# A change to a kernel

A Trainium2 kernel in raw Bass. Each change is traced through the code before it is run; then its result is given, and at the end why.

## The inputs

From the reference program:

~~~python
kernel_name = 'mk_adj_resnorm_d4_adj_r2_ca4e2f'
~~~

The reference program's inputs, by name, type and shape:

~~~text
x: float32 [1354, 256]
adj: float32 [1354, 1354]
L0_gnn_weight: float32 [256, 256]
L1_gnn_W_sa: float32 [256, 256]
L1_gnn_a_sa: float32 [1, 512]
L1_gnn_W_gcnb: float32 [256, 256]
L1_gnn_b_gcnb: float32 [256]
L1_gnn_Wa: float32 [1, 512]
L1_gnn_ba: float32 [1]
L1_gnn_Wb: float32 [1, 512]
L1_gnn_bb: float32 [1]
L2_gnn_W: float32 [256, 256]
L2_gnn_b: float32 [256]
L3_gnn_W_stack: float32 [2, 256, 512]
~~~

## The kernel

This version passes the check below. Parts that the changes do not touch are left out, as marked.

~~~python
from contextlib import ExitStack
import concourse.bass as bass
from concourse import mybir
F32 = mybir.dt.float32
BF16 = mybir.dt.bfloat16
F32R = mybir.dt.float32r
ALU = mybir.AluOpType
ACT = mybir.ActivationFunctionType
AX = mybir.AxisListType
P = 128
BANK = 512
LN_EPS = 1e-5
ATTN_EPS = 1e-5
SLOPE = 0.01
# ... lines 15 to 17 left out
        self.sem = sem
class Own:
    def __init__(self, eng, sem):
        self.eng, self.sem, self.n = eng, sem, 0
# ... lines 22 to 25 left out
    def link(self, ins):
        self.eng.wait_ge(self.sem, self.mark(ins))
def gnn_stack(nc, x, adj, w0, w_sa, a_sa, w_gcn, b_gcn, wa, ba, wb, bb, w2, b2, w3, out):
    N, D = x.shape
    T = -(-N // P)
    FULL = N // P
    TAIL = N - FULL * P
    NP = T * P
    KD = D // P
    assert D == 2 * P and T - FULL == 1 and w3.shape[0] == 2
    CH = [(c, min(c + BANK, N)) for c in range(0, N, BANK)]
    NC = len(CH)
    EB = BANK // P
    BANKS_T = -(-T // EB)
    RING = 4
# ... lines 41 to 51 stand in the diff
        return g * EB, min(g * EB + EB, T)
    ctx = ExitStack()
    with ctx:
# ... lines 55 to 57 left out
        def sem(name):
            return Count(ctx.enter_context(nc.semaphore(name)))
        adjT = sb("adjT", [P, T, NP])
        x_all = sb("x_all", [P, T, D])
        xs = sb("xs", [P, 2, D])
        vbuf = sb("vbuf", [P, 4, D])
        ident = sb("ident", [P, P])
        identb = sb("identb", [P, P], BF16)
        ones = sb("ones", [P, P])
# ... lines 67 to 76 left out
        es = early("es", 8 * BANK, [P, 2, BANK])
        W2 = sb("W2", [P, KD, D])
        W2_base = nc.sbuf_base - KD * D * 4
        W3 = sb("W3", [P, 2, KD, 2 * D])
# ... lines 81 to 102 left out
        rden = sb("rden", [P, G, EB])
# ... lines 104 to 107 left out
        LONG = NP * 4
        SLOT = T * D * 4
        FEAT = -(-T * 2 * (D + 2) * 4 // 32) * 32
        at_e, at_z = 0, FEAT
        at_h, at_x, at_p = at_z + SLOT, at_z + 2 * SLOT, at_z + 3 * SLOT
        at_n = at_p + SLOT
        at_s = at_n + LONG
        at_m = at_s + LONG
# ... lines 116 to 120 left out
        def at(name, offset, shape, dt=F32):
            return nc.alloc_sbuf_tensor_at(name, shape, dt, offset=base + offset)
# ... lines 123 to 141 left out
        cT = at("cT", at_h, [P, KD, NP])
        xb = at("xb", at_x, [P, T, D])
        xp5 = at("xp5", at_p, [P, T, D])
        nslb = at("nslb", at_n, [P, NP])
        esumb = at("esumb", at_s, [P, NP])
        mask_at = [at_m + b * LONG for b in range(3)] + [at_n, at_g, at_s]
        maskT = [at(f"maskT{b}", o, [P, NP], F32R) for b, o in enumerate(mask_at)]
        signs = at("signs", at_g, [P, 2, NP], BF16)
        M3 = at("M3", at_w, [P, 2, KD, D])
        W3T = at("W3T", at_e + 3 * LONG + 8 * D, [P, 2, KD, D])
# ... lines 152 to 161 stand in the diff
        def bankb(b):
            return psum[:, b, :].bitcast(BF16)
        adj_in = [sem("adj_in_0"), sem("adj_in_1"), sem("adj_in_2")]
# ... lines 165 to 178 left out
        class Norm:
            def __init__(s, n):
                s.var_ready, s.rstd_ready, s.x_ready = sem(n + "_var_ready"), sem(n + "_rstd_ready"), sem(n + "_x_ready")
        NA, NB, NM = Norm("binary"), Norm("attn"), Norm("mean")
# ... lines 183 to 196 left out
        class Ready:
            xT_ready, proj_ready = sem("mean_xT_ready"), sem("mean_proj_ready")
        C = Ready
        q_done, qT_ready, s_done, st_ready, rm_step = sem("q_done"), sem("qT_ready"), sem("s_done"), sem("st_ready"), sem("rm_step")
        max_turned, negmax_ready, dgm_ready, max_ready = (
# ... lines 202 to 207 stand in the diff
        NG = Norm("gat")
        block = ctx.enter_context(nc.Block())
        def chunk(g):
# ... lines 211 to 217 stand in the diff
        def tiles_to(g):
            return sum(len(tiles(n)) for n in range(g))
        @block.sync
        def _(sp):
# ... lines 222 to 226 left out
            for g in range(BANKS_T):
                t0, t1 = grp(g)
                t1 = min(t1, FULL)
                sp.dma_start(x_all[:, t0:t1, :], x[t0 * P:t1 * P, :].rearrange("(t p) d -> p t d", p=P)).then_inc(x_in[g].sem, 16)
            sp.wait_ge(pads_zero.sem, 1)
            sp.dma_start(x_all[0:64, FULL, :], x[FULL * P:FULL * P + 64, :]).then_inc(x_in[BANKS_T - 1].sem, 16)
            sp.dma_start(x_all[64:TAIL, FULL, :], x[FULL * P + 64:N, :]).then_inc(x_in[BANKS_T - 1].sem, 16)
# ... lines 234 to 238 left out
            sp.dma_start(adj_rows[64:TAIL, b, 0:N], adj[FULL * P + 64:N, :]).then_inc(adj_in_tail.sem, 16)
            sp.dma_start(W2[:, :, :], w2.rearrange("(k p) n -> p k n", p=P)).then_inc(late_in.sem, 16)
            for l in range(2):
                sp.dma_start(W3[:, l, :, :], w3[l].rearrange("(k p) n -> p k n", p=P)).then_inc(late_in.sem, 16)
# ... lines 243 to 259 left out
        def _(pool):
            nc.gpsimd.memset(ident[:, :], 0.0).then_inc(pool_chain.sem, 1)
# ... lines 262 to 281 left out
            def rsqrt(nm, i):
                r = kk(i)
                pool.wait_ge(nm.var_ready.sem, i + 1)
                nc.gpsimd.tensor_tensor(rstd[0:r, i % 4, :], veps[0:r, i % 4, :], nhalf[0:r, :], ALU.pow)\
                    .then_inc(nm.rstd_ready.sem, 1)
            for i in range(T):
                rsqrt(NA, i)
            for i in range(T):
                r = kk(i)
                pool.wait_ge(NA.x_ready.sem, T)
                nc.gpsimd.tensor_scalar(xp5[0:r, i, :], x_all[0:r, i, :], 0.5, 1.0, ALU.add, ALU.mult).then_inc(xp5_ready.sem, 1)
# ... lines 293 to 306 left out
            def add_bias2(i):
                r = kk(i)
                pool.wait_ge(b2_scaled.sem, i + 1)
                nc.gpsimd.tensor_tensor(bias2[0:r, i, :], bias2[0:r, i, :], x_all[0:r, i, :], ALU.add).then_inc(xb2_ready.sem, 1)
# ... lines 311 to 316 left out
            def add_probs(g, j):
# ... lines 318 to 320 left out
                if j == 0:
                    if g >= 2:
                        pool.wait_ge(gat_den.sem, g - 1)
                    nc.gpsimd.tensor_copy(e, buf(g)[:, 0, 0:w]).then_inc(es_added.sem, 1)
                else:
                    pool.wait_ge(es_added.sem, g * T + j)
                    nc.gpsimd.tensor_tensor(es[0:r, g % 2, 0:w], es[0:r, g % 2, 0:w], buf(g)[0:r, j, 0:w], ALU.add)\
                        .then_inc(es_added.sem, 1)
            for g in range(G - 2):
                for j in range(T):
# ... lines 331 to 345 stand in the diff
            own = Own(act, act_own.sem)
            act.dma_start(w0n[:, :, :], w0.rearrange("(k p) d -> p k d", p=P)).then_inc(w0_in.sem, 16)
            def adj_evac(i):
                if i >= PARTS:
                    act.wait_ge(agga_done.sem, i - PARTS + 1)
                for g in range(BANKS_T):
                    k0, k1 = grp(g)
                    act.wait_ge(adjT_turned.sem, i * BANKS_T + g + 1)
                    src = bank((i % 2) * BANKS_T + g, 0, (k1 - k0) * P).rearrange("p (k n) -> p k n", n=P)
                    nc.scalar.activation(adjT[:, k0:k1, i * P:(i + 1) * P], src, ACT.Copy)
                    nc.scalar.activation(hi[:, i % PARTS, k0:k1, :], src, ACT.Copy).then_inc(adjT_banks_read.sem, 1)
# ... lines 357 to 360 left out
            nc.scalar.activation(w0T[:, :, :], bankb(7)[:, 0:KD * D].rearrange("p (k n) -> p k n", k=KD),
                                 ACT.Copy).then_inc(w0T_ready.sem, 1)
            for g in range(BANKS_T):
                t0, t1 = grp(g)
                act.wait_ge(pos_ps.sem, g + 1)
                nc.scalar.activation(posT[:, :, t0 * P:t1 * P],
                                     bankb(3 + g).rearrange("p (k n) -> p k n", k=KD)[:, :, 0:(t1 - t0) * P],
                                     ACT.Copy).then_inc(posT_ready.sem, 1)
            for i in range(1, T):
                adj_evac(i)
            def degree(n, rows, src, dst):
                act.wait_ge(act_own.sem, own.mark(nc.scalar.activation(signs[0:rows, n % 2, 0:N], src, ACT.Sign)))
# ... lines 373 to 421 left out
            def w3T_evac(l):
                if l == 1:
                    act.wait_ge(m3_ps.sem, 1)
                for half in range(2):
                    act.wait_ge(w3_turned.sem, 2 * l + half + 1)
                    nc.scalar.activation(W3T[:, half, :, :], bank(half).rearrange("p (k n) -> p k n", k=KD),
                                         ACT.Copy).then_inc(w3T_ready.sem, 1)
            def m3_evac(l):
                act.wait_ge(m3_ps.sem, l + 1)
                nc.scalar.activation(M3[:, l, :, :], bank(2).rearrange("p (k n) -> p k n", k=KD),
                                     ACT.Copy).then_inc(m3_ready.sem, 1)
            def gate(i):
                r = kk(i)
                act.wait_ge(gate_in.sem, i + 1)
                nc.scalar.activation(vbuf[0:r, i % 4, :], vbuf[0:r, i % 4, :], ACT.Tanh, scale=0.5).then_inc(gate_ready.sem, 1)
            def high_half(i):
                r = kk(i)
                act.wait_ge(NB.x_ready.sem, i + 1)
                nc.scalar.activation(xhl[0:r, i, 0, :], x_all[0:r, i, :], ACT.Copy).then_inc(xh_ready.sem, 1)
            def scale_b2(i):
# ... lines 442 to 445 left out
                nc.scalar.activation(bias2[0:r, i, :], b2b[0:r, :], ACT.Copy, scale=brow[0:r, i:i + 1]).then_inc(b2_scaled.sem, 1)
# ... lines 447 to 457 left out
            for c, (c0, c1) in enumerate(CH):
                for m in range(KD):
                    act.wait_ge(c_done.sem, c * KD + m + 1)
                    nc.scalar.activation(cT[:, m, c0:c1], bank(c * KD + m, 0, c1 - c0), ACT.Copy).then_inc(cT_ready.sem, 1)
            def xT_evac(i):
                r = kk(i)
                act.wait_ge(c_turned.sem, i + 1)
                nc.scalar.activation(xT[0][:, :, i * P:i * P + r], bank(2 + i % 2, 0, KD * P)
                                     .rearrange("p (k n) -> p k n", k=KD)[:, :, 0:r], ACT.Copy).then_inc(C.xT_ready.sem, 1)
            def wh_evac(i):
                r = kk(i)
                act.wait_ge(wh_done.sem, i + 1)
                nc.scalar.activation(Wh[0][0:r, i, :], psum[0:r, 5, 0:D], ACT.Copy).then_inc(C.proj_ready.sem, 1)
            def q_evac(g):
# ... lines 472 to 484 stand in the diff
                if g >= 1:
                    act.wait_ge(max_ready.sem, g)
                for n, i in enumerate(tiles(g)):
                    r = kk(i)
                    nc.scalar.activation(dg[0:r, n, :], ident[0:r, :], ACT.Copy, scale=negmax[0:r, n:n + 1]).then_inc(dgm_ready.sem, 1)
            def exp_probs(g, j):
                r, w = kk(j), chunk(g)[2]
                act.wait_ge(sub_done.sem, g * T + j + 1)
                nc.scalar.activation(buf(g)[0:r, j, 0:w], buf(g)[0:r, j, 0:w], ACT.Exp).then_inc(prob_ready.sem, 1)
# ... lines 494 to 500 stand in the diff
                    act.wait_ge(rden_spread.sem, g)
                for n, i in enumerate(tiles(g)):
                    r = kk(i)
                    nc.scalar.activation(dgd[0:r, n, :], ident[0:r, :], ACT.Copy, scale=rden[0:r, g, n:n + 1]).then_inc(dgd_ready.sem, 1)
            def rdb_evac(g):
                w = chunk(g)[2]
                act.wait_ge(rden_spread.sem, g + 1)
                if g >= 1:
                    act.wait_ge(gat_read.sem, g)
# ... lines 510 to 517 stand in the diff
                if s >= 1:
                    wh_evac(s - 1)
                if s == 6:
                    q_evac(0)
                if s >= 7:
                    st_copy(0, s - 7)
# ... lines 524 to 608 stand in the diff
            own.link(nc.vector.memset(x_all[:, FULL, :], 0.0))
            nc.vector.memset(adj_rows[:, :, N:NP], 0.0).then_inc(pads_zero.sem, 1)
# ... lines 611 to 613 left out
            own.link(nc.vector.memset(Ub[:, :, :, :], 0.0))
            dve.wait_ge(w0_in.sem, 16)
            own.link(nc.vector.tensor_scalar(w0neg[:, :, :], w0n[:, :, :], 0.0, None, ALU.is_lt))
# ... lines 617 to 626 left out
            def positive(g):
                t0, t1 = grp(g)
                dve.wait_ge(x_in[g].sem, 48 if g == BANKS_T - 1 else 16)
                nc.vector.tensor_scalar(pos[:, t0:t1, :], x_all[:, t0:t1, :], 0.0, None, ALU.is_gt).then_inc(pos_ready.sem, 1)
# ... lines 631 to 651 left out
            def norm_stats(nm, i, v):
                r = kk(i)
                own.link(nc.vector.bn_stats(stats[0:r, i % 4, :], v))
                nc.vector.memset(idle[:, :], 0.0)
                own.link(nc.vector.bn_aggr(mv[0:r, i % 4, :], stats[0:r, i % 4, :]))
                nc.vector.tensor_scalar(veps[0:r, i % 4, :], mv[0:r, i % 4, 1:2], LN_EPS, None, ALU.add).then_inc(nm.var_ready.sem, 1)
# ... lines 658 to 797 left out
            def run_max(g, j):
                r, w, n = kk(j), chunk(g)[2], g * T + j
                m, src = rm[0:r, g % 2, 0:w], psum[0:r, SB[n % 3], 0:w]
                dve.wait_ge(s_done.sem, n + 1)
                if j == 0:
                    if g >= 2:
                        dve.wait_ge(max_turned.sem, g - 1)
                    nc.vector.tensor_copy(m, src).then_inc(rm_step.sem, 1)
                else:
                    dve.wait_ge(rm_step.sem, n)
                    nc.vector.tensor_tensor(m, src, m, ALU.max).then_inc(rm_step.sem, 1)
            def max_reduce(g):
                dve.wait_ge(max_turned.sem, g + 1)
                if g >= 1:
                    dve.wait_ge(dgm_ready.sem, tiles_to(g))
                whole = [i for i in tiles(g) if kk(i) == P]
                last = nc.vector.tensor_reduce(negmax[:, 0:len(whole)], bank(6, 0, len(whole) * P).rearrange("p (t n) -> p t n", n=P),
                                               AX.X, ALU.max, negate=True)
                if len(whole) < len(tiles(g)):
                    n = len(whole)
                    last = nc.vector.tensor_reduce(negmax[0:TAIL, n:n + 1], psum[0:TAIL, 6, n * P:(n + 1) * P], AX.X, ALU.max, negate=True)
                last.then_inc(negmax_ready.sem, 1)
            def soft_step(g, j):
                c0, c1, w = chunk(g)
                if j < T:
                    r = kk(j)
                    if j == 0:
                        dve.wait_ge(max_ready.sem, g + 1)
                    dve.wait_ge(st_ready.sem, g * T + j + 1)
                    nc.vector.tensor_tensor(buf(g)[0:r, j, 0:w], buf(g)[0:r, j, 0:w], psum[0:r, 7, 0:w], ALU.add).then_inc(sub_done.sem, 1)
                if j >= 2:
                    r = kk(j - 2)
                    dve.wait_ge(es_added.sem, g * T + j - 1)
                    nc.vector.tensor_tensor(buf(g)[0:r, j - 2, 0:w], buf(g)[0:r, j - 2, 0:w], adjT[0:r, j - 2, c0:c1], ALU.mult)\
                        .then_inc(pt_ready.sem, 1)
            def rden_cols(g):
# ... lines 834 to 866 stand in the diff
            def finish_out(i):
                r = kk(i)
                if i >= 2:
                    dve.wait_ge(out_done[i % 2].sem, 16 * (i // 2))
                dve.wait_ge(NG.rstd_ready.sem, i + 1)
                nc.vector.tensor_scalar(xs[0:r, i % 2, :], vbuf[0:r, i % 4, :], mv[0:r, i % 4, 0:1], rstd[0:r, i % 4, :], ALU.subtract,
# ... lines 873 to 950 stand in the diff
            pe.wait_ge(ident_ready.sem, 2)
            def adj_turn(i):
# ... lines 953 to 1038 left out
            def spread_left(c):
                c0, c1 = CH[c]
# ... lines 1041 to 1160 left out
            def c_proj(i):
                r = kk(i)
                pe.wait_ge(cT_ready.sem, KD * ((i * P) // BANK + 1))
                if i == 0:
                    pe.wait_ge(gate_in.sem, T)
                if i >= 2:
                    pe.wait_ge(NM.var_ready.sem, i - 1)
# ... lines 1168 to 1171 left out
            def turn_mean(i):
                r = kk(i)
                pe.wait_ge(NM.x_ready.sem, i + 1)
                if i >= 2:
                    pe.wait_ge(C.xT_ready.sem, i - 1)
                if i == 0:
                    pe.wait_ge(cT_ready.sem, NC * KD)
# ... lines 1179 to 1181 left out
            def wh_mean(i):
                r = kk(i)
                pe.wait_ge(C.xT_ready.sem, i + 1)
                if i >= 1:
                    pe.wait_ge(C.proj_ready.sem, i)
                for k in range(KD):
                    last = nc.tensor.matmul(psum[0:r, 5, 0:D], xT[0][:, k, i * P:i * P + r], W3[:, 0, k, 0:D],
                                            start=(k == 0), stop=(k == KD - 1))
                last.then_inc(wh_done.sem, 1)
            def q_mul(g):
                l = g // NC
                c0, c1, w = chunk(g)
                if l == 0:
                    pe.wait_ge(C.xT_ready.sem, tiles(g)[-1] + 1)
                else:
                    pe.wait_ge(xT1_ready.sem, g - NC + 1)
# ... lines 1198 to 1214 stand in the diff
                l, r, n = g // NC, kk(j), g * T + j
                c0, c1, w = chunk(g)
                if j == 0:
                    pe.wait_ge(qT_ready.sem, KD * (g + 1))
                if l == 0:
                    pe.wait_ge(C.xT_ready.sem, j + 1)
                else:
# ... lines 1222 to 1227 stand in the diff
                last.then_inc(s_done.sem, 1)
            def max_turn(g):
# ... lines 1230 to 1238 stand in the diff
                last.then_inc(max_turned.sem, 1)
            def max_spread(g):
                if g >= 1:
                    pe.wait_ge(sub_done.sem, T * g)
                else:
                    pe.wait_ge(NM.var_ready.sem, T)
                for n, i in enumerate(tiles(g)):
                    r = kk(i)
                    pe.wait_ge(dgm_ready.sem, tiles_to(g) + n + 1)
                    last = nc.tensor.matmul(bank(7, n * P, n * P + r), ones[0:r, :], dg[0:r, n, 0:r], start=True, stop=True)
                last.then_inc(max_ready.sem, 1)
            def sum_t(g, j):
                r, w = kk(j), chunk(g)[2]
                pe.wait_ge(pt_ready.sem, g * T + j + 1)
                if j == 0:
                    if g >= 1:
# ... lines 1255 to 1280 stand in the diff
                    last = nc.tensor.matmul(bank(6, n * P, n * P + r), ones[0:r, :], dgd[0:r, n, 0:r], start=True, stop=True)
                last.then_inc(rden_spread.sem, 1)
            def wh1(i):
                r = kk(i)
                pe.wait_ge(xT1_ready.sem, (i * P) // BANK + 1)
# ... lines 1286 to 1318 stand in the diff
                if s < T:
                    turn_mean(s)
                if s + 4 < T:
# ... lines 1322 to 1324 left out
                if s == 6:
                    q_mul(0)
                if s >= 7:
                    s_tile(0, s - 7)
# ... lines 1329 to 1403 stand in the diff
    import numpy as _np
    import concourse.bacc as _bacc
    from concourse import mybir as _mybir
# ... lines 1407 to 1417 left out
~~~

## The check

Each version is built for the chip and then run in the instruction-level simulator with its race detector on. The run must end, and the outputs must be finite and agree with the reference within bounds. A version can fail by a data race, a semaphore race, a deadlock, NaN or inf, wrong values, a read of memory that it has not written, or a refusal by the build. The simulator fills memory that was never written with NaN and refuses most reads of bytes that still belong to an earlier tile.

## Change 1, to the kernel above

~~~diff
--- before.py
+++ after.py
@@ -41,11 +41,11 @@
     MASKS = 6
     PARTS = 3
     XW = [6, 7, 3, 4, 5, 6]
-    LATE = {2: 2, 5: 3, 8: 4}
-    RM2 = [0, 0, 0, 0, 2, 1, 2, 2, 1, 1, 1]
-    QB = [0, 5, 2, 5, 5, 5]
+    QB = [(0, 1), (2, 3), (5, 0), (0, 1), (0, 1), (2, 3)]
     SB = [0, 1, 4]
     G = 2 * NC
+    LEAD_S = 4
+    CROSS = 2 * EB
     def kk(k):
         return P if k < FULL else TAIL
     def grp(g):
@@ -152,10 +152,11 @@
         Wh = [at("Wh0", 0, [P, T, D]), at("Wh1", at_h, [P, T, D])]
         xT = [at("xT0", SLOT, [P, KD, NP]), at("xT1", at_z, [P, KD, NP])]
         QT = at("QT", at_x, [P, KD, NP])
-        ST = [at("ST0", at_p, [P, T, BANK]), at("ST1", at_m, [P, T, BANK]), at("ST2", 0, [P, T, BANK])]
+        ST = [at("ST0", at_p, [P, T, BANK]), at("ST1", at_m, [P, T, BANK])]
         rdb = nc.alloc_sbuf_tensor_at("rdb", [P, BANK], F32, offset=dots_base)
         dgd = nc.alloc_sbuf_tensor_at("dgd", [P, EB, P], F32, offset=W2_base)
-        x1n = at("x1n", at_x, [P, T, D])
+        x1n = at("x1n", 0, [P, T - CROSS, D])
+        tmp2 = at("tmp2", 4 * D * EB, [P, KD, BANK])
         psum = ctx.enter_context(nc.psum_tensor("psum", [P, 8, BANK], F32))
         def bank(b, lo_=0, hi_=BANK):
             return psum[:, b, lo_:hi_]
@@ -202,6 +203,7 @@
             sem("max_turned"), sem("negmax_ready"), sem("dgm_ready"), sem("max_ready"))
         sub_done, prob_ready, es_added, pt_ready = sem("sub_done"), sem("prob_ready"), sem("es_added"), sem("pt_ready")
         sum_done, gat_den, gat_read, xT1_ready = sem("sum_done"), sem("gat_den"), sem("gat_read"), sem("xT1_ready")
+        yT_ready, y_turned, y_read = sem("yT_ready"), sem("y_turned"), sem("y_read")
         rden_ready, dgd_ready, rden_spread, rdb_ready = sem("rden_ready"), sem("dgd_ready"), sem("rden_spread"), sem("rdb_ready")
         wh1_done, wh1_ready, x1_turned, x1n_ready, out_ready = (
             sem("wh1_done"), sem("wh1_ready"), sem("x1_turned"), sem("x1n_ready"), sem("out_ready"))
@@ -211,7 +213,7 @@
             c0, c1 = CH[g % NC]
             return c0, c1, c1 - c0
         def buf(g):
-            return ST[2] if g == G - 1 else ST[g % 2]
+            return ST[g % 2]
         def tiles(g):
             c0, c1, _ = chunk(g)
             return range(c0 // P, -(-c1 // P))
@@ -331,15 +333,13 @@
                     add_probs(g, j)
             for j in range(T):
                 add_probs(G - 2, j)
-                if j == 6:
-                    rsqrt(NG, 0)
-                if j == 9:
-                    rsqrt(NG, 1)
+                if 6 <= j < 6 + EB:
+                    rsqrt(NG, j - 6)
             for j in range(T):
                 add_probs(G - 1, j)
-                if j in LATE:
-                    rsqrt(NG, LATE[j])
-            for i in range(2 + len(LATE), T):
+                if 5 <= j < 5 + EB:
+                    rsqrt(NG, EB + j - 5)
+            for i in range(CROSS, T):
                 rsqrt(NG, i)
         @block.scalar
         def _(act):
@@ -472,13 +472,13 @@
                 c0, c1, w = chunk(g)
                 for m in range(KD):
                     act.wait_ge(q_done.sem, g * KD + m + 1)
-                    nc.scalar.activation(QT[:, m, c0:c1], bank(QB[g] + m, 0, w), ACT.Copy).then_inc(qT_ready.sem, 1)
+                    nc.scalar.activation(QT[:, m, c0:c1], bank(QB[g][m], 0, w), ACT.Copy).then_inc(qT_ready.sem, 1)
             def st_copy(g, j):
                 r, w = kk(j), chunk(g)[2]
                 n = g * T + j
                 act.wait_ge(rm_step.sem, n + 1)
                 if j == 0 and g >= 2:
-                    act.wait_ge(sum_done.sem, min(g - 1, NC))
+                    act.wait_ge(sum_done.sem, g - 1)
                 nc.scalar.activation(buf(g)[0:r, j, 0:w], psum[0:r, SB[n % 3], 0:w], ACT.Copy).then_inc(st_ready.sem, 1)
             def max_diag(g):
                 act.wait_ge(negmax_ready.sem, g + 1)
@@ -494,7 +494,7 @@
             def wh1_evac(i):
                 r = kk(i)
                 act.wait_ge(wh1_done.sem, i + 1)
-                nc.scalar.activation(Wh[1][0:r, i, :], psum[0:r, 2 + i % 2, 0:D], ACT.Copy).then_inc(wh1_ready.sem, 1)
+                nc.scalar.activation(Wh[1][0:r, i, :], bank(5, (i % 2) * D, (i % 2 + 1) * D)[0:r, :], ACT.Copy).then_inc(wh1_ready.sem, 1)
             def den_diag(g):
                 act.wait_ge(rden_ready.sem, g + 1)
                 if g >= 1:
@@ -510,8 +510,11 @@
                 nc.scalar.activation(rdb[:, 0:w], bank(6, 0, w), ACT.Copy).then_inc(rdb_ready.sem, 1)
             def x1_copy(i):
                 r = kk(i)
-                act.wait_ge(x1_turned.sem, i + 1)
-                nc.scalar.activation(x1n[0:r, i, :], psum[0:r, i % 2, 0:D], ACT.Copy).then_inc(x1n_ready.sem, 1)
+                act.wait_ge(x1_turned.sem, i - CROSS + 1)
+                if i == CROSS:
+                    act.wait_ge(sum_done.sem, NC)
+                nc.scalar.activation(x1n[0:r, i - CROSS, :], bank(5, (i % 2) * D, (i % 2 + 1) * D)[0:r, :], ACT.Copy)\
+                    .then_inc(x1n_ready.sem, 1)
             for s in range(T + 1):
                 if s < T:
                     xT_evac(s)
@@ -524,85 +527,61 @@
             for j in range(T - 6, T):
                 st_copy(0, j)
             q_evac(1)
+            max_diag(0)
             q_evac(2)
-            for j in range(3):
-                st_copy(1, j)
-            max_diag(0)
-            st_copy(1, 3)
-            st_copy(1, 4)
-            for j in range(T):
-                exp_probs(0, j)
-                if j + 5 < T:
-                    st_copy(1, j + 5)
-            max_diag(1)
-            for j in range(4):
-                exp_probs(1, j)
-            den_diag(0)
-            n = 0
-            for j in range(4, T):
-                exp_probs(1, j)
-                if j == 6:
-                    rdb_evac(0)
-                for _ in range(RM2[j]):
-                    st_copy(2, n)
-                    n += 1
-            while n < T:
-                st_copy(2, n)
-                n += 1
+            def both(g, s):
+                st_copy(g + 1, s)
+                exp_probs(g, s)
+            for g in (0, 1):
+                for s in range(T):
+                    both(g, s)
+                    if g == 1 and s == 0:
+                        den_diag(0)
+                    if g == 1 and s == 2:
+                        rdb_evac(0)
+                max_diag(g + 1)
             q_evac(3)
-            max_diag(2)
-            for j in range(T):
-                exp_probs(2, j)
-            den_diag(1)
-            st_copy(3, 0)
-            st_copy(3, 1)
-            rdb_evac(1)
-            st_copy(3, 2)
-            st_copy(3, 3)
+            for s in range(CROSS):
+                both(2, s)
+                if s == 0:
+                    den_diag(1)
+                if s == 2:
+                    rdb_evac(1)
+            for s in range(CROSS, T):
+                exp_probs(2, s)
             den_diag(2)
-            st_copy(3, 4)
-            st_copy(3, 5)
+            q_evac(4)
+            for i in range(2):
+                wh1_evac(i)
             rdb_evac(2)
-            for j in range(6, T):
+            for i in range(2, 4):
+                wh1_evac(i)
+            for j in range(CROSS, T):
                 st_copy(3, j)
-            for i in range(4):
+            for i in range(4, 6):
                 wh1_evac(i)
+            q_evac(5)
             max_diag(3)
-            for i in range(4, T):
+            for i in range(6, T):
                 wh1_evac(i)
-            for j in range(7):
-                exp_probs(3, j)
-            q_evac(4)
-            for j in range(7, T):
-                exp_probs(3, j)
-                st_copy(4, j - 7)
-            for j in range(T - 7, T):
-                st_copy(4, j)
-            q_evac(5)
-            for j in range(4):
-                st_copy(5, j)
+            for s in range(T):
+                both(3, s)
+                if s >= CROSS:
+                    x1_copy(s)
             max_diag(4)
-            for j in range(4, 7):
-                st_copy(5, j)
-            for j in range(T):
-                if j + 7 < T:
-                    st_copy(5, j + 7)
-                exp_probs(4, j)
-                if j == 4:
-                    x1_copy(0)
-                    x1_copy(1)
-                if j == 8:
-                    x1_copy(2)
-            x1_copy(3)
+            for s in range(T):
+                both(4, s)
+                if s == 0:
+                    den_diag(3)
+                if s == 2:
+                    rdb_evac(3)
             max_diag(5)
             for j in range(T):
                 exp_probs(5, j)
-                if j == 4:
-                    x1_copy(4)
-                if j == 7:
-                    x1_copy(5)
-            for i in range(6, T):
-                x1_copy(i)
+                if j == 0:
+                    den_diag(4)
+                if j == 2:
+                    rdb_evac(4)
         @block.vector
         def _(dve):
             own = Own(dve, dve_own.sem)
@@ -834,33 +813,41 @@
                 dve.wait_ge(gat_den.sem, g + 1)
                 whole = [n for n in tiles(g) if kk(n) == P]
                 n = len(whole)
-                last = nc.vector.reciprocal(rden[:, g, 0:n], bank(5, 0, n))
+                last = nc.vector.reciprocal(rden[:, g, 0:n], bank(6, 0, n))
                 if n < len(tiles(g)):
-                    last = nc.vector.reciprocal(rden[0:TAIL, g, n:n + 1], psum[0:TAIL, 5, n:n + 1])
+                    last = nc.vector.reciprocal(rden[0:TAIL, g, n:n + 1], psum[0:TAIL, 6, n:n + 1])
                 last.then_inc(rden_ready.sem, 1)
             def finish_t(g):
+                l = g // NC
                 c0, c1, w = chunk(g)
-                t = vbuf[:, :, :].rearrange("p (k a) n -> p k (a n)", k=KD)[:, :, 0:w]
+                t = (tmp2[:, :, :] if l else vbuf[:, :, :].rearrange("p (k a) n -> p k (a n)", k=KD))[:, :, 0:w]
                 dve.wait_ge(rdb_ready.sem, g + 1)
                 dve.wait_ge(sum_done.sem, g + 1)
                 nc.vector.tensor_tensor(t, psum[:, 2:4, 0:w], rdb[:, 0:w].unsqueeze(1).to_broadcast([P, KD, w]), ALU.mult)\
                     .then_inc(gat_read.sem, 1)
                 dve.wait_ge(gat_read.sem, g + 1)
-                own.link(nc.vector.tensor_tensor(t, t, xT[0][:, :, c0:c1], ALU.add))
-                nc.vector.scalar_tensor_tensor(out=xT[1][:, :, c0:c1], in0=t, scalar=SLOPE, in1=t, op0=ALU.mult, op1=ALU.max)\
-                    .then_inc(xT1_ready.sem, 1)
+                own.link(nc.vector.tensor_tensor(t, t, xT[l][:, :, c0:c1], ALU.add))
+                if l:
+                    nc.vector.scalar_tensor_tensor(out=QT[:, :, c0:c1], in0=t, scalar=SLOPE, in1=t, op0=ALU.mult, op1=ALU.max)\
+                        .then_inc(yT_ready.sem, 1)
+                else:
+                    nc.vector.scalar_tensor_tensor(out=xT[1][:, :, c0:c1], in0=t, scalar=SLOPE, in1=t, op0=ALU.mult, op1=ALU.max)\
+                        .then_inc(xT1_ready.sem, 1)
+            def finish_y(i):
+                r = kk(i)
+                v = vbuf[0:r, i % 4, :]
+                dve.wait_ge(y_turned.sem, i + 1)
+                nc.vector.tensor_tensor(v, bank(5, (i % 2) * D, (i % 2 + 1) * D)[0:r, :], x_all[0:r, i, :], ALU.add)\
+                    .then_inc(y_read.sem, 1)
+                dve.wait_ge(y_read.sem, i + 1)
+                norm_stats(NG, i, v)
             def finish_n(i):
-                r, g = kk(i), NC + (i * P) // BANK
+                r, n = kk(i), i - CROSS
                 v = vbuf[0:r, i % 4, :]
-                if i == tiles(g)[0]:
-                    rden_cols(g)
-                    dve.wait_ge(rden_ready.sem, g + 1)
-                dve.wait_ge(x1n_ready.sem, i + 1)
-                dve.wait_ge(sum_done.sem, NC + i + 1)
-                n = i - tiles(g)[0]
-                nc.vector.scalar_tensor_tensor(out=v, in0=psum[0:r, 2 + i % 2, 0:D], scalar=rden[0:r, g, n:n + 1],
-                                               in1=x1n[0:r, i, :], op0=ALU.mult, op1=ALU.add).then_inc(gat_read.sem, 1)
-                dve.wait_ge(gat_read.sem, NC + i + 1)
+                dve.wait_ge(x1n_ready.sem, n + 1)
+                dve.wait_ge(sum_done.sem, G + n)
+                own.link(nc.vector.scalar_tensor_tensor(out=v, in0=psum[0:r, SB[n], 0:D], scalar=rden[0:r, G - 1, n:n + 1],
+                                                        in1=x1n[0:r, n, :], op0=ALU.mult, op1=ALU.add))
                 own.link(nc.vector.scalar_tensor_tensor(out=v, in0=v, scalar=SLOPE, in1=v, op0=ALU.mult, op1=ALU.max))
                 own.link(nc.vector.tensor_tensor(v, v, x_all[0:r, i, :], ALU.add))
                 norm_stats(NG, i, v)
@@ -873,78 +860,62 @@
                                         ALU.mult).then_inc(out_ready.sem, 1)
             for j in range(T):
                 run_max(0, j)
-            for j in range(3):
-                run_max(1, j)
             max_reduce(0)
-            run_max(1, 3)
-            run_max(1, 4)
-            for j in range(T + 2):
-                soft_step(0, j)
-                if j + 5 < T:
-                    run_max(1, j + 5)
-            max_reduce(1)
-            for j in range(4):
-                soft_step(1, j)
-            rden_cols(0)
-            n = 0
-            for j in range(4, T + 2):
-                soft_step(1, j)
-                if j == 6:
-                    finish_t(0)
-                for _ in range(RM2[j] if j < T else 0):
-                    run_max(2, n)
-                    n += 1
-            while n < T:
-                run_max(2, n)
-                n += 1
-            max_reduce(2)
-            for j in range(T + 2):
-                soft_step(2, j)
-            rden_cols(1)
-            run_max(3, 0)
-            run_max(3, 1)
-            finish_t(1)
-            run_max(3, 2)
-            run_max(3, 3)
+            def both(g, s):
+                if s < T:
+                    run_max(g + 1, s)
+                soft_step(g, s)
+            for g in (0, 1):
+                for s in range(T + 2):
+                    both(g, s)
+                    if g == 1 and s == 0:
+                        rden_cols(0)
+                    if g == 1 and s == 2:
+                        finish_t(0)
+                max_reduce(g + 1)
+            for s in range(CROSS):
+                both(2, s)
+                if s == 0:
+                    rden_cols(1)
+                if s == 2:
+                    finish_t(1)
+            for s in range(CROSS, T + 2):
+                soft_step(2, s)
             rden_cols(2)
-            run_max(3, 4)
-            run_max(3, 5)
             finish_t(2)
-            for j in range(6, T):
+            for j in range(CROSS, T):
                 run_max(3, j)
             max_reduce(3)
-            for j in range(T + 2):
-                soft_step(3, j)
-                if j >= 7 and j < T:
-                    run_max(4, j - 7)
-            for j in range(T - 7, T):
-                run_max(4, j)
-            for j in range(4):
-                run_max(5, j)
+            for s in range(T + 2):
+                both(3, s)
             max_reduce(4)
-            for j in range(4, 7):
-                run_max(5, j)
-            for j in range(T + 2):
-                if j + 7 < T:
-                    run_max(5, j + 7)
-                soft_step(4, j)
-                if j == 6:
-                    finish_n(0)
-                if j == 7:
-                    finish_out(0)
-                if j == 9:
-                    finish_n(1)
-                if j == 10:
-                    finish_out(1)
+            for s in range(T + 2):
+                both(4, s)
+                if s == 0:
+                    rden_cols(3)
+                if s == 2:
+                    finish_t(3)
+                if 6 <= s < 6 + EB:
+                    finish_y(s - 6)
+                if 7 <= s < 7 + EB:
+                    finish_out(s - 7)
             max_reduce(5)
-            for j in range(T + 2):
-                soft_step(5, j)
-                if j in LATE:
-                    finish_n(LATE[j])
-                if j - 1 in LATE:
-                    finish_out(LATE[j - 1])
-            for i in range(2 + len(LATE), T):
-                finish_n(i)
+            for s in range(T + 2):
+                soft_step(5, s)
+                if s == 0:
+                    rden_cols(4)
+                if s == 3:
+                    finish_t(4)
+                if 5 <= s < 5 + EB:
+                    finish_y(EB + s - 5)
+                if 6 <= s < 6 + EB:
+                    finish_out(EB + s - 6)
+            rden_cols(5)
+            dve.wait_ge(rden_ready.sem, G)
+            finish_n(CROSS)
+            for i in range(CROSS, T):
+                if i + 1 < T:
+                    finish_n(i + 1)
                 finish_out(i)
         @block.tensor
         def _(pe):
@@ -1198,17 +1169,19 @@
                 if g == 0:
                     pe.wait_ge(cT_ready.sem, NC * KD)
                 if g == 1:
+                    pe.wait_ge(C.xT_ready.sem, T)
+                if g == 2:
                     pe.wait_ge(C.proj_ready.sem, T)
-                    pe.wait_ge(NM.var_ready.sem, T)
+                    pe.wait_ge(st_ready.sem, T - 1)
                 if g == 3:
-                    pe.wait_ge(rdb_ready.sem, 1)
-                if g >= 4:
-                    pe.wait_ge(rdb_ready.sem, NC)
-                    pe.wait_ge(negmax_ready.sem, 4)
-                    pe.wait_ge(qT_ready.sem, KD * g)
+                    pe.wait_ge(st_ready.sem, NC * T)
+                if g == 4:
+                    pe.wait_ge(st_ready.sem, NC * T + CROSS)
+                if g == 5:
+                    pe.wait_ge(gat_read.sem, NC)
                 for m in range(KD):
                     for k in range(KD):
-                        last = nc.tensor.matmul(bank(QB[g] + m, 0, w), M3[:, l, k, m * P:(m + 1) * P], xT[l][:, k, c0:c1],
+                        last = nc.tensor.matmul(bank(QB[g][m], 0, w), M3[:, l, k, m * P:(m + 1) * P], xT[l][:, k, c0:c1],
                                                 start=(k == 0), stop=(k == KD - 1))
                     last.then_inc(q_done.sem, 1)
             def s_tile(g, j):
@@ -1222,6 +1195,10 @@
                     pe.wait_ge(xT1_ready.sem, (j * P) // BANK + 1)
                 if n >= 3:
                     pe.wait_ge(st_ready.sem, n - 2)
+                if g == 1 and j == 1:
+                    pe.wait_ge(qT_ready.sem, KD * 3)
+                if g == 3 and j == CROSS + 1:
+                    pe.wait_ge(qT_ready.sem, KD * 5)
                 for k in range(KD):
                     last = nc.tensor.matmul(psum[0:r, SB[n % 3], 0:w], xT[l][:, k, j * P:j * P + r], QT[:, k, c0:c1],
                                             start=(k == 0), stop=(k == KD - 1))
@@ -1230,9 +1207,10 @@
                 pe.wait_ge(rm_step.sem, T * (g + 1))
                 if g >= 1:
                     pe.wait_ge(negmax_ready.sem, g)
-                pe.wait_ge(qT_ready.sem, KD * [3, 3, 4, 4, 6, 6][g])
-                if 2 <= g <= 3:
-                    pe.wait_ge(rdb_ready.sem, g - 1 if g == 2 else NC)
+                if g == 0:
+                    pe.wait_ge(NM.var_ready.sem, T)
+                if g >= 2:
+                    pe.wait_ge(rdb_ready.sem, [1, 3, 3, 4][g - 2])
                 for n, i in enumerate(tiles(g)):
                     r = kk(i)
                     last = nc.tensor.transpose(psum[0:r, 6, n * P:(n + 1) * P], rm[:, g % 2, n * P:n * P + r], ident[:, :])
@@ -1255,26 +1233,25 @@
                         pe.wait_ge(gat_read.sem, g)
                     else:
                         pe.wait_ge(C.proj_ready.sem, T)
-                        pe.wait_ge(qT_ready.sem, KD * NC)
+                        pe.wait_ge(qT_ready.sem, KD * 2)
+                    if g == NC:
+                        pe.wait_ge(qT_ready.sem, KD * G)
+                        pe.wait_ge(wh1_ready.sem, T)
                 for m in range(KD):
-                    last = nc.tensor.matmul(bank(2 + m, 0, w), Wh[0][0:r, j, m * P:(m + 1) * P], buf(g)[0:r, j, 0:w],
+                    last = nc.tensor.matmul(bank(2 + m, 0, w), Wh[g // NC][0:r, j, m * P:(m + 1) * P], buf(g)[0:r, j, 0:w],
                                             start=(j == 0), stop=(j == T - 1))
                 if j == T - 1:
                     last.then_inc(sum_done.sem, 1)
             def den(g):
                 pe.wait_ge(es_added.sem, T * (g + 1))
-                pe.wait_ge(qT_ready.sem, KD * [3, 4, 4, 6, 6, 6][g])
+                pe.wait_ge(negmax_ready.sem, [2, 3, 3, 5, 6, 6][g])
                 if g >= 1:
-                    pe.wait_ge(rden_ready.sem, g)
+                    pe.wait_ge(rdb_ready.sem, min(g, G - 1))
                 for n, i in enumerate(tiles(g)):
                     r = kk(i)
-                    last = nc.tensor.matmul(psum[0:r, 5, n:n + 1], es[:, g % 2, n * P:n * P + r], ones[:, 0:1], start=True, stop=True)
+                    last = nc.tensor.matmul(psum[0:r, 6, n:n + 1], es[:, g % 2, n * P:n * P + r], ones[:, 0:1], start=True, stop=True)
                 last.then_inc(gat_den.sem, 1)
             def spread_rden(g):
-                pe.wait_ge(negmax_ready.sem, min(g + 2, NC))
-                if g >= 1:
-                    pe.wait_ge(rdb_ready.sem, g)
-                pe.wait_ge(qT_ready.sem, KD * [3, 4, 4][g])
                 for n, i in enumerate(tiles(g)):
                     r = kk(i)
                     pe.wait_ge(dgd_ready.sem, tiles_to(g) + n + 1)
@@ -1286,33 +1263,45 @@
                 if i >= 2:
                     pe.wait_ge(wh1_ready.sem, i - 1)
                 else:
-                    pe.wait_ge(gat_read.sem, NC)
+                    pe.wait_ge(C.proj_ready.sem, T)
+                    pe.wait_ge(qT_ready.sem, KD * NC)
                 for k in range(KD):
-                    last = nc.tensor.matmul(psum[0:r, 2 + i % 2, 0:D], xT[1][:, k, i * P:i * P + r], W3[:, 1, k, 0:D],
+                    last = nc.tensor.matmul(bank(5, (i % 2) * D, (i % 2 + 1) * D)[0:r, :], xT[1][:, k, i * P:i * P + r], W3[:, 1, k, 0:D],
                                             start=(k == 0), stop=(k == KD - 1))
                 last.then_inc(wh1_done.sem, 1)
             def turn_x1(i):
                 r = kk(i)
-                pe.wait_ge(st_ready.sem, G * T)
-                if i >= 2:
-                    pe.wait_ge(x1n_ready.sem, i - 1)
+                pe.wait_ge(xT1_ready.sem, NC)
+                if i - CROSS < 2:
+                    pe.wait_ge(wh1_ready.sem, T)
+                else:
+                    pe.wait_ge(x1n_ready.sem, i - CROSS - 1)
                 for k in range(KD):
-                    last = nc.tensor.transpose(psum[0:r, i % 2, k * P:(k + 1) * P], xT[1][:, k, i * P:i * P + r], ident[:, :])
+                    last = nc.tensor.transpose(bank(5, (i % 2) * D + k * P, (i % 2) * D + (k + 1) * P)[0:r, :],
+                                               xT[1][:, k, i * P:i * P + r], ident[:, :])
                 last.then_inc(x1_turned.sem, 1)
-            def sum_n(i):
-                r, g = kk(i), NC + (i * P) // BANK
-                b = 2 + i % 2
-                n = i - tiles(g)[0]
-                pe.wait_ge(gat_read.sem, NC + max(i - 1, 0))
-                if i == 0:
-                    pe.wait_ge(wh1_ready.sem, T)
-                for j in range(T):
-                    q = kk(j)
-                    if n == 0:
-                        pe.wait_ge(pt_ready.sem, g * T + j + 1)
-                    last = nc.tensor.matmul(psum[0:r, b, 0:D], buf(g)[0:q, j, n * P:n * P + r], Wh[1][0:q, j, :],
+            def turn_y(i):
+                r = kk(i)
+                pe.wait_ge(yT_ready.sem, (i * P) // BANK + 1)
+                if i < 2:
+                    pe.wait_ge(x1n_ready.sem, T - CROSS)
+                else:
+                    pe.wait_ge(y_read.sem, i - 1)
+                for k in range(KD):
+                    last = nc.tensor.transpose(bank(5, (i % 2) * D + k * P, (i % 2) * D + (k + 1) * P)[0:r, :],
+                                               QT[:, k, i * P:i * P + r], ident[:, :])
+                last.then_inc(y_turned.sem, 1)
+            def sum_last(j):
+                q = kk(j)
+                pe.wait_ge(pt_ready.sem, (G - 1) * T + j + 1)
+                if j == 0:
+                    pe.wait_ge(st_ready.sem, G * T)
+                for n, i in enumerate(range(CROSS, T)):
+                    r = kk(i)
+                    last = nc.tensor.matmul(psum[0:r, SB[n], 0:D], buf(G - 1)[0:q, j, n * P:n * P + r], Wh[1][0:q, j, :],
                                             start=(j == 0), stop=(j == T - 1))
-                last.then_inc(sum_done.sem, 1)
+                    if j == T - 1:
+                        last.then_inc(sum_done.sem, 1)
             for i in range(4):
                 c_proj(i)
             for s in range(T + 1):
@@ -1329,75 +1318,95 @@
             for j in range(T - 6, T):
                 s_tile(0, j)
             q_mul(1)
+            max_turn(0)
             q_mul(2)
-            for j in range(T):
-                s_tile(1, j)
-                if j == 2:
-                    max_turn(0)
-                if j == 4:
-                    max_spread(0)
+            s_tile(1, 0)
+            max_spread(0)
+            for s in range(1, LEAD_S):
+                s_tile(1, s)
             for j in range(T):
                 sum_t(0, j)
-                if j == 3:
+                if j + LEAD_S < T:
+                    s_tile(1, j + LEAD_S)
+                if j == T - LEAD_S:
                     max_turn(1)
-                if j == 5:
+                if j == T - 2:
                     max_spread(1)
             den(0)
-            for j in range(T):
-                s_tile(2, j)
-                if j == 1:
+            for s in range(LEAD_S):
+                s_tile(2, s)
+                if s == 1:
                     spread_rden(0)
-            q_mul(3)
             for j in range(T):
                 sum_t(1, j)
-                if j == 3:
+                if j + LEAD_S < T:
+                    s_tile(2, j + LEAD_S)
+                if j == T - LEAD_S:
                     max_turn(2)
-                if j == 5:
+                if j == T - 2:
                     max_spread(2)
+                    q_mul(3)
             den(1)
-            s_tile(3, 0)
-            s_tile(3, 1)
-            spread_rden(1)
-            s_tile(3, 2)
-            s_tile(3, 3)
+            for s in range(LEAD_S):
+                s_tile(3, s)
+                if s == 1:
+                    spread_rden(1)
             for j in range(T):
                 sum_t(2, j)
+                if j + LEAD_S < CROSS:
+                    s_tile(3, j + LEAD_S)
             den(2)
-            s_tile(3, 4)
-            s_tile(3, 5)
+            q_mul(4)
+            wh1(0)
             spread_rden(2)
-            for j in range(6, T):
+            for i in range(1, 4):
+                wh1(i)
+            for j in range(CROSS, T):
                 s_tile(3, j)
-            for i in range(4):
+            wh1(4)
+            wh1(5)
+            q_mul(5)
+            max_turn(3)
+            wh1(6)
+            wh1(7)
+            max_spread(3)
+            for i in range(CROSS, T):
                 wh1(i)
-            max_turn(3)
-            for i in range(4, 7):
-                wh1(i)
-            max_spread(3)
-            for i in range(7, T):
-                wh1(i)
-            q_mul(4)
+            for s in range(LEAD_S):
+                s_tile(4, s)
             for j in range(T):
-                s_tile(4, j)
-            q_mul(5)
+                sum_t(3, j)
+                if j + LEAD_S < T:
+                    s_tile(4, j + LEAD_S)
+                if j < T - CROSS:
+                    turn_x1(CROSS + j)
+                if j == T - LEAD_S:
+                    max_turn(4)
+                if j == T - 2:
+                    max_spread(4)
+            den(3)
+            for s in range(LEAD_S):
+                s_tile(5, s)
+                if s == 1:
+                    spread_rden(3)
             for j in range(T):
-                s_tile(5, j)
-                if j == 3:
-                    max_turn(4)
-                if j == 6:
-                    max_spread(4)
-            turn_x1(0)
-            turn_x1(1)
-            for g in range(NC, G):
-                den(g)
-                for i in tiles(g):
-                    sum_n(i)
-                    if i + 2 < T:
-                        turn_x1(i + 2)
-                    if i == 1:
-                        max_turn(5)
-                    if i == 2:
-                        max_spread(5)
+                sum_t(4, j)
+                if j + LEAD_S < T:
+                    s_tile(5, j + LEAD_S)
+                if 2 <= j < 2 + EB:
+                    turn_y(j - 2)
+                if j == T - LEAD_S:
+                    max_turn(5)
+                if j == T - 2:
+                    max_spread(5)
+            den(4)
+            for j in range(T):
+                sum_last(j)
+                if j == 0:
+                    spread_rden(4)
+                if 3 <= j < 3 + EB:
+                    turn_y(EB + j - 3)
+            den(5)
 _INS = ['x', 'adj', 'L0_gnn_weight', 'L1_gnn_W_sa', 'L1_gnn_a_sa', 'L1_gnn_W_gcnb', 'L1_gnn_b_gcnb', 'L1_gnn_Wa',
         'L1_gnn_ba', 'L1_gnn_Wb', 'L1_gnn_bb', 'L2_gnn_W', 'L2_gnn_b', 'L3_gnn_W_stack']
 def kernel(**inputs):
~~~

### Trace

1. The diff, in order.
- Constants: `LATE` and `RM2` go, `QB` becomes bank pairs, and `LEAD_S = 4`, `CROSS = 2 * EB = 8` are added.
- Layout: `ST2` goes, `x1n` shrinks to T-8 tiles at offset 0, and `tmp2` sits at 4096. `buf(g)` is now `ST[g % 2]`.
- Semaphores: `yT_ready`, `y_turned` and `y_read` are added.
- Pool: the `rsqrt(NG, ...)` calls are re-placed.
- ACT: `q_evac` banks, the `st_copy` guard, `wh1_evac` and `x1_copy` (halves of bank 5), and the whole schedule.
- DVE: denominators in bank 6, `finish_t` for l=1, new `finish_y`, changed `finish_n`, new schedule.
- PE: `q_mul`, `s_tile`, `max_turn`, `sum_t`, `den` and `spread_rden` waits; `wh1`, `turn_x1`, `turn_y`, `sum_last`; new schedule.

2. Sizes. `QB` has six entries, so G=6 and NC=3. `SB[n]` with n=i-8 allows T up to 11, and the removed `RM2` has 11 entries. `q_mul(2)` writes bank 0 after `st_ready >= T - 1`. With T=11 the last bank-0 tile of group 0 is n=9, copied at count 10 = T-1. With T=10 that count would be one short. The extra waits at (1,1), n=12, and (3,9), n=42, both land on bank 0 when T=11. T=11 is taken, and FULL=10.

3. Do the overlays clash? SLOT is 11*256*4 = 11264. `x1n` holds 3072 bytes and `tmp2` holds 4096..8192, both inside `Wh0`. `Wh0` is last read by `sum_t(2, .)`. `x1_copy(8)` waits `sum_done >= 3`, and `finish_t(3)` waits `sum_done >= 4`. Both reuses come after the last reader. `ST0` is 22528 bytes = SLOT + 2 LONG, ending exactly at `at_m`.

4. First groups. `q_mul(1)` into banks 2,3 waits `C.xT_ready >= 11`, so `xT_evac` has left them. `q_mul(2)` into 5,0 waits `proj_ready >= 11` and `st_ready >= 10`. `s_tile(1,0)` is n=11, bank 4, and `s_tile(1,1)` waits `qT_ready >= 6`. ACT runs `q_evac(1)`, `max_diag(0)`, `q_evac(2)` while PE runs `q_mul(1)`, `max_turn(0)`, `q_mul(2)`; no cycle.

5. Steady loop, g=0. `sum_t(0,j)` needs `pt_ready` j+1, from `soft_step(0,j+2)`, which stands behind `run_max(1,j+2)`. PE has issued `s_tile(1, .)` up to j+3 by then. At j=7 `max_turn(1)` wants `rm_step` 22, and tile 10 went out at j=6. At j=9 `max_spread(1)` wants `sub_done` 11 and dgm counts 5..8; ACT and DVE reach these without more from PE. The lead of four tiles suffices.

6. Bank 6. `den(0)` waits `negmax_ready >= 2`, past `max_reduce(1)`. `spread_rden(0)` waits `dgd_ready`, hence `rden_ready`, so the reciprocal has read the columns. `max_turn(2)` waits `rdb_ready >= 1`. `den(1)` waits negmax 3, and `den(2)` waits rdb 2. Each writer follows the previous reader.

7. Groups 2 and 3 crossing. `q_mul(3)` waits `st_ready >= 33`. `s_tile(3,4)` wants `xT1_ready` 2 from `finish_t(1)`, placed at DVE s=2, before `sum_t(2,0)` passes `gat_read >= 2`. `q_mul(4)` waits `st_ready >= 41`, which covers n=39 (bank 0) and n=40 (bank 1). `s_tile(3,9)` waits `qT_ready >= 10`. `q_mul(5)` into 2,3 waits `gat_read >= 3`. The wh1 chain, ACT order 0,1,rdb,2,3,copies,4,5,`q_evac(5)`,`max_diag(3)`,6.., matches the PE order.

8. Does bank 5 in halves collide? `wh1(0)` writes columns 0:256 and `wh1(1)` writes 256:512. `wh1(1)` waits only for `proj_ready` and `qT_ready >= 6` (plus `xT1_ready`), not `wh1_ready >= 1`. ACT's `wh1_evac(0)` may read the same bank and quadrants while PE writes. The Trainium skill's PSUM page says such a pair collides even at disjoint columns. `spread_rden(2)` lies between them on PE but waits for nothing of that evac. This is a possible overlap, timing-dependent; `turn_x1` and `turn_y` repeat the shape.

9. Group 3 loop on PE: before it, `s_tile(4,0..3)`. Then per j: `sum_t(3,j)`, `s_tile(4,j+4)`, and `if j < T - CROSS: turn_x1(CROSS + j)`.
- j=0: `s_tile(4,4)`, `turn_x1(8)` with `wh1_ready >= 11`, satisfied.
- j=1: `s_tile(4,5)`, `turn_x1(9)`, the same wait.
- j=2: `s_tile(4,6)`, `turn_x1(10)`; i-CROSS=2, so `pe.wait_ge(x1n_ready.sem, 1)`.

10. Who raises `x1n_ready` to 1? Only `x1_copy(8)`. On ACT it stands in `for s in range(T): both(3, s); if s >= CROSS: x1_copy(s)`, so it comes after `both(3,7)` and `both(3,8)`. `both(3,7)` begins with `st_copy(4,7)`, n=51, waiting `rm_step >= 52`. That is `run_max(4,7)` on DVE, which waits `s_done >= 52`. That increment belongs to `s_tile(4,7)`, which PE issues at j=3, after `turn_x1(10)`.

11. Can anything break this? PE is in order and its wait stands in its own stream, so j=3 is not reached. `st_copy(4,7)` heads ACT's queue, with no earlier `x1_copy` in the schedule. DVE's `both(3,7)` also starts with the blocked `run_max(4,7)`. No other engine raises `x1n_ready`, `rm_step` or `s_done`. The cycle is PE (x1n 1) -> ACT (rm_step 52) -> DVE (s_done 52) -> PE, independent of timing. With T=10 there would be no third turn, but step 2 rules that out.

12. Remaining places. `finish_y`'s vbuf reuse: `finish_out(i)` precedes `finish_y(i+4)` on DVE. `sum_last` writes banks 0,1,4 after `st_ready >= 66`. `max_turn(5)` waits rdb 4, raised by `rdb_evac(3)` in ACT's group 4 loop at s=2. None changes the finding.

13. Weighing. The deadlock at `turn_x1(10)` is certain on every schedule. The bank-5 overlap of step 8 comes earlier in program order, but it depends on timing and on whether the detector reports disjoint columns, so it ranks second. The forecast is that the run stops with PE, ACT and DVE waiting on each other in the group 3 loop.

Verdict before the run: it deadlocks (chance of passing: 4 in 100).

### Result

The version failed with a data race.

~~~text
PsumBankConflict: PSUM bank conflict (core 0): Activation READ(psum) and the earlier PE WRITE(psum) both use PSUM bank 5, partitions 0-31, and nothing orders them: the earlier instruction is PE instruction #1051 and engine Activation is only synchronized with PE instructions through #1046.
Prior Instruction I-4312 :  PE Matmult out=[dt.float32@psum_set+2816:[[4096, 128], [1, 256]]] in=[dt.float32@W3_set+1536:[[2048, 128], [1, 256]], dt.float32@xT1_90_set+1536:[[2816, 128], [1, 128]]] start_tensor_calc=False stop_tensor_calc=True tile_size=(128, 128) tile_position=(0, 0)  update:S[wh1_done]++1
Current Instruction I-1199 : ACT Activation wait:S[wh1_done]>=1 out=[dt.float32@Wh1_88_set:[[2816, 128], [1, 256]]] in=[dt.float32@psum_set+2560:[[4096, 128], [1, 256]], 0, 1, 0] func=ActivationFunctionType.Copy  update:S[wh1_ready]++1
~~~

## Trying a fix

Step 8 found this: PE #1051, at `psum` offset 2816, is `wh1(1)`; Activation I-1199, at 2560, is `wh1_evac(0)`, synchronized only through #1046. A repair needs full bank-5 turns in `wh1`, `turn_x1`, `turn_y`, and later `turn_x1` calls for steps 9 to 11's deadlock.

~~~diff
--- before.py
+++ after.py
@@ -1261,6 +1261,6 @@
                 r = kk(i)
                 pe.wait_ge(xT1_ready.sem, (i * P) // BANK + 1)
-                if i >= 2:
-                    pe.wait_ge(wh1_ready.sem, i - 1)
+                if i >= 1:
+                    pe.wait_ge(wh1_ready.sem, i)
                 else:
                     pe.wait_ge(C.proj_ready.sem, T)
@@ -1273,8 +1273,8 @@
                 r = kk(i)
                 pe.wait_ge(xT1_ready.sem, NC)
-                if i - CROSS < 2:
+                if i == CROSS:
                     pe.wait_ge(wh1_ready.sem, T)
                 else:
-                    pe.wait_ge(x1n_ready.sem, i - CROSS - 1)
+                    pe.wait_ge(x1n_ready.sem, i - CROSS)
                 for k in range(KD):
                     last = nc.tensor.transpose(bank(5, (i % 2) * D + k * P, (i % 2) * D + (k + 1) * P)[0:r, :],
@@ -1284,8 +1284,8 @@
                 r = kk(i)
                 pe.wait_ge(yT_ready.sem, (i * P) // BANK + 1)
-                if i < 2:
+                if i == 0:
                     pe.wait_ge(x1n_ready.sem, T - CROSS)
                 else:
-                    pe.wait_ge(y_read.sem, i - 1)
+                    pe.wait_ge(y_read.sem, i)
                 for k in range(KD):
                     last = nc.tensor.transpose(bank(5, (i % 2) * D + k * P, (i % 2) * D + (k + 1) * P)[0:r, :],
@@ -1379,6 +1379,6 @@
                 if j + LEAD_S < T:
                     s_tile(4, j + LEAD_S)
-                if j < T - CROSS:
-                    turn_x1(CROSS + j)
+                if LEAD_S <= j < LEAD_S + T - CROSS:
+                    turn_x1(CROSS + j - LEAD_S)
                 if j == T - LEAD_S:
                     max_turn(4)
~~~

Each bank-5 write now waits for the previous half's reader. `turn_x1(9)` follows `s_tile(4, 9)`, so ACT can finish `both(3, 8)` and `x1_copy(8)`; `turn_x1(10)` likewise follows `s_tile(4, 10)`. The stricter `y_read` counts need DVE only up to score tiles already issued. The new risk is a cycle through these tighter waits, but none shows when the orders are followed. An overlay race in a left-out line, hidden so far, remains the larger doubt. Chance of passing: 80 in 100.

The patched version passed the check.

The pass confirms that the waits and the moved `turn_x1` calls together leave neither a race nor a deadlock; the patched version was not run on a chip. The patch cures the fault. It gives up overlapping PE's write of one half with the copy or add of the other. The printed lines show no further place. The `turn_x1`, `turn_y` and schedule hunks were not tested alone.

## Why change 1 failed

The rule that decides is the one in the message and on the Trainium skill's PSUM page: two engines are kept apart by bank and quadrant, not by columns. Before the change `psum[0:r, 2 + i % 2, 0:D]` put neighbouring tiles in different banks, so `wh1_ready >= i - 1` covered each reuse. With both halves in bank 5 that count is one short.

For the deadlock that this race hid, the rule is that an in-order engine must not wait for a count whose producer stands behind work that it issues later. A chip would be harmed whenever the write and the read overlap: the page measured TensorE writes against ScalarE reads at disjoint columns raising `PSUM_COLLISION`, with colliding reads mostly wrong.

The trace in hindsight. Step 8 found the exact pair, and step 13 misjudged it. Step 13 ranked it second because "it depends on timing and on whether the detector reports disjoint columns". Step 8 had already cited the rule that disjoint columns collide. The race detector asks whether anything orders the pair, and the printed waits of `wh1(1)`, and of `spread_rden(2)` in front of it, show that nothing does. That made the report as certain as the deadlock, and `wh1(1)` stands well before `turn_x1(10)` in PE's stream.

The deadlock of steps 9 to 11 holds when recounted, but no run showed it, since the race stopped the version first. The patched version lacks it: `turn_x1(8)`, `turn_x1(9)` and `turn_x1(10)` now stand at j=4, 5 and 6, behind `s_tile(4,8)`, `s_tile(4,9)` and `s_tile(4,10)`. Tightening the count in `turn_x1` without moving the calls would have blocked PE one turn sooner, at `turn_x1(9)`. Step 8's remark on `turn_x1` and `turn_y` is also right; the patched version has stricter waits there.

To carry over. When a change packs two in-flight tiles into column halves of one PSUM bank, on partitions of the same quadrants, check that the second tile's write and the first tile's read on the other engine are ordered, one way or the other. A pair of such accesses from two engines that nothing orders, directly or through other waits, counts as a certain detector report, ranked by its place in the program.
